# A change to a kernel

A Trainium2 kernel in raw Bass. Each change is traced through the code before it is run; then its result is given, and at the end why.

## The inputs

From the reference program:

~~~python
kernel_name = 'mk_prb_d1_jaxref_r8_3b51a7'
_drawn_inputs = setup_inputs
def setup_inputs(seed: int=0):
    np.random.seed(seed)
    _w = jnp.asarray
    def _L0_attn_setup():
        import jax, jax.numpy as jnp
        import numpy as np
        B, S, D, H = (2, 256, 256, 16)
        HD = D // H
        key = jax.random.key(seed)
        ks = jax.random.split(key, 5)
        scale = 0.02
        return {'hidden_states': jax.random.normal(ks[0], (B, S, D), dtype=jnp.float32), 'Wqkv_w': jax.random.normal(ks[1], (3 * D, D), dtype=jnp.float32) * scale, 'Wqkv_b': jax.random.normal(ks[2], (3 * D,), dtype=jnp.float32) * scale, 'out_w': jax.random.normal(ks[3], (D, D), dtype=jnp.float32) * scale, 'out_b': jax.random.normal(ks[4], (D,), dtype=jnp.float32) * scale}
    _L0_attn_in = _L0_attn_setup()
    def _L0_ffn_setup():
        import jax, jax.numpy as jnp
        import numpy as np
        CAP_FACTOR = 1.25
        MIN_CAPACITY = 4
        def _capacity(num_tokens, num_experts):
            cap = int(np.floor(CAP_FACTOR * num_tokens / num_experts))
            cap += cap % 2
            return max(cap, MIN_CAPACITY)
        key = jax.random.key(seed)
        k1, k2, k3, k4 = jax.random.split(key, 4)
        B, S, H, I, E = (4, 256, 256, 1024, 8)
        inputs = jax.random.normal(k1, (B, S, H), dtype=jnp.float32)
        gate_weight = jax.random.normal(k2, (E, H), dtype=jnp.float32) * np.sqrt(0.1 / H)
        wi = jax.random.normal(k3, (E, H, I), dtype=jnp.float32) * np.sqrt(0.1 / H)
        wo = jax.random.normal(k4, (E, I, H), dtype=jnp.float32) * np.sqrt(0.1 / I)
        return {'inputs': inputs, 'gate_weight': gate_weight, 'wi': wi, 'wo': wo}
    _L0_ffn_in = _L0_ffn_setup()
    _d = {'L0_attn_hidden_states': _L0_attn_in['hidden_states'], 'L0_attn_Wqkv_w': _L0_attn_in['Wqkv_w'], 'L0_attn_Wqkv_b': _L0_attn_in['Wqkv_b'], 'L0_attn_out_w': _L0_attn_in['out_w'], 'L0_attn_out_b': _L0_attn_in['out_b'], 'L0_ffn_gate_weight': _L0_ffn_in['gate_weight'], 'L0_ffn_wi': _L0_ffn_in['wi'], 'L0_ffn_wo': _L0_ffn_in['wo']}
    _x0 = _d['L0_attn_hidden_states']
    _d['L0_attn_hidden_states'] = jax.random.normal(jax.random.fold_in(jax.random.key(seed), 1), (4, 512, 256), dtype=_x0.dtype)
    del _x0
    return _d
def setup_inputs(seed=0):
    import zlib
    import numpy as np
    out = dict(_drawn_inputs(seed))
    spreads = {}
    factors = {'L0_attn_Wqkv_w': 8.0,
     'L0_attn_Wqkv_b': 7.451,
     'L0_attn_out_w': 5.837,
     'L0_attn_out_b': 12.34,
     'L0_ffn_gate_weight': 5.624,
     'L0_ffn_wi': 5.288,
     'L0_ffn_wo': 5.146}
    for name, (base, spread) in spreads.items():
        noise = np.random.default_rng([zlib.crc32(name.encode()), seed]).standard_normal(out[name].shape)
        drawn = base * np.exp(spread * noise) if base else spread * noise
        out[name] = jnp.asarray(drawn.astype(out[name].dtype))
    for name, factor in factors.items():
        out[name] = (out[name] * factor).astype(out[name].dtype)
    return out
~~~

## The kernel

This version passes the check below. Parts that the changes do not touch are left out, as marked.

~~~python
from contextlib import ExitStack
import concourse.bass as bass
from concourse import mybir
F32 = mybir.dt.float32
F32R = mybir.dt.float32r
BF16 = mybir.dt.bfloat16
I32 = mybir.dt.int32
ALU = mybir.AluOpType
ACT = mybir.ActivationFunctionType
AX_X = mybir.AxisListType.X
P = 128
HIGH, LOW = 0, 1
Q_TERMS = (HIGH, LOW, HIGH)
K_TERMS = (HIGH, HIGH, LOW)
def before(index, limit):
    return index < limit if isinstance(index, int) else True
def after(index, limit):
    return index > limit if isinstance(index, int) else True
def transformer_block(nc, x_in, wqkv_in, bqkv_in, wo_in, bo_in, gate_in, wi_in, wout_in, out):
    B, S, D = x_in.shape
    T = B * S
    NT = T // P
    TB = S // P
    KT = D // P
    H = 16
    HD = D // H
    E, _, FF = wi_in.shape
    CAP = int(1.25 * T / E)
    CAP += CAP % 2
    FT = FF // P
    HALF = FT // 2
    SLOTS = E * CAP
    EPS = 1e-5
    SCALE = float(HD) ** -0.5
    NTERM = len(Q_TERMS)
    MAX_ROW = NTERM * HD
    ROWS = MAX_ROW + 2
    HALF_ROWS = P // 2
    HG = 4
    HP = HG // 2
    BP = H // 2
# ... lines 42 to 48 stand in the diff
    ROUTE_TILES = (NT // 2, NT)
    ROUTE_BANK = 3
    ROW_BANKS = (0, 4)
    QK_BANKS = (4, 5, 2)
    QK_FIRST = 3
    RAW_AT = (5, 7, 9, 11)
    LOW_AT = (12, 14)
    XT_BANKS = (0, 4, 0, 0)
    HIDDEN_BANKS = (0, 6)
    SPARE_BANK = 4
    STACK = BP * S
# ... lines 60 to 66 stand in the diff
            return ctx.enter_context(nc.semaphore(name))
        base = (nc.sbuf_base + 31) // 32 * 32
        ARENA = 206 * 1024
        ctx.enter_context(nc.sbuf_tensor("arena", [P, ARENA // 4], F32))
        cursor = [0]
        def place(name, shape, dtype, at=None):
            size = 2 if dtype == BF16 else 4
            for n in shape[1:]:
                size *= n
            size = (size + 31) // 32 * 32
            offset = cursor[0] if at is None else at
            tensor = nc.alloc_sbuf_tensor_at(name, shape, dtype, offset=base + offset)
            if at is None:
                cursor[0] += size
                assert cursor[0] <= ARENA, (name, cursor[0])
            return tensor, offset + size
        def new(name, shape, dtype):
            return place(name, shape, dtype)[0]
        acc = new("acc", [P, NT, D], F32)
        xn = new("xn", [P, NT, D], F32)
        vg = new("vg", [P, NT, VG], F32)
        woT_h = new("woT_h", [P, KT, D], F32R)
        woT_l = new("woT_l", [P, KT, D], F32R)
        r_stack = cursor[0]
# ... lines 91 to 96 stand in the diff
        wo_h, at = place("wo_h", [P, FT, D], F32R, at)
        wo_l, at = place("wo_l", [P, FT, D], F32R, at)
# ... lines 99 to 104 stand in the diff
        r_weights = cursor[0]
        wT_h = new("wT_h", [P, KT, 2 * D + VG], F32R)
        wT_l = new("wT_l", [P, KT, 2 * D + VG], F32R)
        w_rows = new("w_rows", [P, 3 * KT, D], F32)
        woT = place("woT", [P, KT, D], F32, r_weights + 2 * KT * (2 * D + VG) * 4)[0]
        xd_odd, at = place("xd_odd", [P, 3, D], F32, r_weights)
        g32, at = place("g32", [P, 2, 2, CAP], F32, at)
        assert at <= r_weights + 2 * KT * (2 * D + VG) * 4
        turned, at = place("turned", [P, S // 32, 32], F32, r_weights)
        ctx_sb, at = place("ctx_sb", [P, S // 32, 32], F32, at)
        ctxT, at = place("ctxT", [P, S], F32, at)
        ctxT_h, at = place("ctxT_h", [P, S], F32R, at)
        vslot, at = place("vslot", [P, 2, TB, HG, 32], F32, at)
        assert at <= r_weights + 2 * KT * (2 * D + VG) * 4
        mrow, at = place("mrow", [32, 2, P], F32R, r_weights + 2 * KT * (2 * D + VG) * 4 + KT * D * 4)
        negm, at = place("negm", [P, 2, HG * TB], F32, at)
        mpart, at = place("mpart", [P, 2, HG, 2, TB], F32R, at)
        rsum, at = place("rsum", [P, 2, S // 32], F32, at)
        assert at <= cursor[0]
        ctxT_l, at = place("ctxT_l", [P, S], F32R, cursor[0])
        prj, at = place("prj", [P, 2, S], F32, at)
        raw_wi = new("raw_wi", [P, KT, FF], F32)
        raw_wo = new("raw_wo", [P, FT, D], F32)
        zeros = place("zeros", [P, D], F32, cursor[0])[0]
        xd_even = new("xd_even", [P, 3, D], F32)
        xd = (xd_even, xd_odd)
        gate_rows = place("gate_rows", [E, D], F32, cursor[0])[0]
        xdT_h = new("xdT_h", [P, KT, CAP], F32R)
# ... lines 133 to 139 stand in the diff
        y_rows = new("y_rows", [P, 3, D], F32)
        bvb, at = place("bvb", [P, KT, P], F32, r_rows)
        assert at <= cursor[0]
        ident = new("ident", [P, P], F32)
        ones_r = new("ones_r", [2, S], F32)
        earlier = new("earlier", [P, P], BF16)
# ... lines 146 to 148 left out
        m_i = place("m_i", [P, NT * E], I32, r_probs)[0]
        m_low = place("m_low", [P, NT * E], I32, r_probs + 4 * NT * E)[0]
        m_same = place("m_same", [P, NT * E], F32, r_probs + 8 * NT * E)[0]
        m_later = place("m_later", [P, NT * E], F32, r_probs + 12 * NT * E)[0]
# ... lines 153 to 176 left out
        ps = ctx.enter_context(nc.psum_tensor("ps", [P, 8, 512], F32))
        parts_d = nc.dram_tensor("parts_scratch", [B, 2, 2, D, S], F32).ap()
        xd_d = nc.dram_tensor("slots_scratch", [SLOTS + T, D], F32).ap()
        yd_d = nc.dram_tensor("expert_rows_scratch", [SLOTS, D], F32).ap()
        d_x = [sem(f"d_x{b}") for b in range(B)]
        d_w, d_small, d_zero = sem("d_w"), sem("d_small"), sem("d_zero")
        s_const, s_pool, s_warm = sem("s_const"), sem("s_pool"), sem("s_warm")
        s_ln, s_var, s_root, s_xn = sem("s_ln"), sem("s_var"), sem("s_root"), sem("s_xn")
        s_wT, s_wTh, s_wTl = sem("s_wT"), sem("s_wTh"), sem("s_wTl")
        s_xT, s_xTh, s_xTl = sem("s_xT"), sem("s_xTh"), sem("s_xTl")
        s_v, s_vg = sem("s_v"), sem("s_vg")
# ... lines 188 to 194 stand in the diff
        d_raw = [sem(f"d_raw{k}") for k in range(4)]
        w_hi = [sem(f"w_hi{k}") for k in range(4)]
        w_lo = [sem(f"w_lo{k}") for k in range(4)]
        s_yhalf = sem("s_yhalf")
        s_xdT0, s_xdh0, s_xdl0 = sem("s_xdT0"), sem("s_xdh0"), sem("s_xdl0")
        d_xd, s_xdT, s_xdh, s_xdl = [sem(f"d_xd{n}") for n in range(4)], sem("s_xdT"), sem("s_xdh"), sem("s_xdl")
        s_h, s_gelu, s_gh, s_gl = sem("s_h"), sem("s_gelu"), sem("s_gh"), sem("s_gl")
        s_y, s_yT, s_yb, s_yr, d_y = sem("s_y"), sem("s_yT"), sem("s_yb"), sem("s_yr"), sem("d_y")
        d_gather = [sem(f"d_gather{b}") for b in range(B)]
        s_wy, s_comb = sem("s_wy"), sem("s_comb")
        d_stack = [sem(f"d_stack{n}") for n in range(4)]
        d_ones = [sem("d_ones0"), sem("d_ones1")]
        s_vz, s_vslot = sem("s_vz"), sem("s_vslot")
        s_smax, s_red, s_mhi, s_msplit = sem("s_smax"), sem("s_red"), sem("s_mhi"), sem("s_msplit")
        s_mT, s_mev = sem("s_mT"), sem("s_mev")
        d_mrow = [sem("d_mrow0"), sem("d_mrow1")]
        s_st, s_exp, s_pv = sem("s_st"), sem("s_exp"), sem("s_pv")
        s_pt, s_rs, s_ctx = sem("s_pt"), sem("s_rs"), sem("s_ctx")
        s_cT, s_cTh, s_cTl, s_prj = sem("s_cT"), sem("s_cTh"), sem("s_cTl"), sem("s_prj")
        s_last_pt, s_last_rs = sem("s_last_pt"), sem("s_last_rs")
        s_last_ctx, s_last_cT = sem("s_last_ctx"), sem("s_last_cT")
        s_last_op, s_last_acc = sem("s_last_op"), sem("s_last_acc")
        s_woh, s_wol = sem("s_woh"), sem("s_wol")
        s_op, s_acc, d_out = sem("s_op"), sem("s_acc"), sem("d_out")
# ... lines 219 to 244 left out
        def row_bank(e):
            return ROW_BANKS[1] if after(e, 0) else ROW_BANKS[0]
        def back_bank(e):
            return SPARE_BANK if e < E - 1 else 6
        def max_bank(g):
            return 7 if g else SPARE_BANK
        def first_pair(g):
            return g % GPB // 2 * HG + g % 2
        def head_pair(g, pr, half, is_k, rows):
            lo = half * HALF_ROWS
            return stack[lo:lo + rows, g // GPB % 2, int(is_k), first_pair(g) + 2 * pr, :]
# ... lines 256 to 258 left out
        assert FIRST_OF[E] == 16
        def wait_used(eng, k, e):
            if k < 2:
                eng.wait_ge(s_h, HALF * e + 2 * (k + 1))
            else:
                eng.wait_ge(s_yhalf if k == 2 else s_y, e + 1)
        def rows_sem(e):
            return d_xd[e if e < 2 else 2 + e % 2]
        def load_rows(eng, e):
            rows = xd[e % 2]
            if e == 2:
# ... lines 270 to 279 stand in the diff
        @block.sync
        def _(sp):
            for b in range(B):
                if b == 2:
                    sp.wait_ge(d_w, 16 * LOADS_W)
                sp.dma_start(acc[:, b * TB:(b + 1) * TB, :], x_tiles[b]).then_inc(d_x[b], 16)
            def load_piece(k, e):
                if after(e, 0):
                    sp.wait_ge(w_lo[k], e)
                if k < 2:
                    src = wi_flat[:, bass.ds(e * KT, KT), (k % 2) * HALF * P:(k % 2 + 1) * HALF * P]
                else:
                    src = wout_flat[:, bass.ds(e * FT + (k % 2) * HALF, HALF), :]
# ... lines 293 to 301 stand in the diff
            for n in range(N_QK):
                b, m = divmod(n, QK_TILES)
                sp.wait_ge(s_lo, n + 1)
# ... lines 305 to 311 stand in the diff
                    load_piece(WEIGHTS_BEHIND.index(n), 1)
            def expert(e):
                if before(e, E - 2):
                    load_rows(sp, e + 2)
                if after(e, 0):
                    store_rows(e - 1)
                if after(e, 0) and before(e, E - 1):
# ... lines 319 to 325 left out
            def load_max(g):
                sp.wait_ge(s_mev, g + 1)
                for pr in range(HP):
                    for half in range(2):
                        row = half * HALF_ROWS + MAX_ROW
                        dst = stack[row:row + 2, g // GPB % 2, 0, first_pair(g) + 2 * pr, :].rearrange("r (i t) -> r i t", t=P)
                        at = 2 * TB * (HP * half + pr)
                        sp.dma_start(dst.bitcast(F32), mrow[at:at + 2 * TB, g % 2, :].bitcast(F32)).then_inc(d_mrow[g % 2], 16)
            load_max(0)
            store_rows(E - 1)
            for g in range(1, GROUPS):
                load_max(g)
                if g % GPB == 3 and g > GPB:
                    b = g // GPB - 1
                    sp.wait_ge(s_acc, 4 * b + 4)
                    sp.dma_start(out_tiles[b], acc[:, b * TB:(b + 1) * TB, :]).then_inc(d_out, 16)
            for n, (first, end) in enumerate(LAST_PIECES):
                sp.wait_ge(s_last_acc, n + 1)
                sp.dma_start(out_tiles[B - 1][:, first:end, :], acc[:, (B - 1) * TB + first:(B - 1) * TB + end, :]).then_inc(d_out, 16)
            sp.wait_ge(d_out, 16 * (B - 1 + len(LAST_PIECES)))
        @block.gpsimd
        def _(pool):
            pool.memset(ident[:], 0.0).then_inc(s_pool, 1)
# ... lines 349 to 351 left out
            pool.affine_select(out=ident[:], in_=ident[:], compare_op=ALU.not_equal, fill=1.0, base=0,
# ... lines 353 to 358 left out
            for e in range(E):
                pool.memset(descend[:, e:e + 1], float(E - e)).then_inc(s_const, 1)
                pool.memset(starts[:, e:e + 1], float(e * CAP)).then_inc(s_const, 1)
            pool.iota(m_i[:], [[1, NT * E]], base=0, channel_multiplier=-1).then_inc(s_const, 1)
# ... lines 363 to 370 stand in the diff
                           zeros[:, :].unsqueeze(1).to_broadcast([P, per, D])).then_inc(d_zero, 16)
            def split_low(k, e):
                pool.wait_ge(w_hi[k], e + 1)
                pool.tensor_tensor(piece(k, wi_l, wo_l), piece(k, raw_wi, raw_wo), piece(k, wi_h, wo_h).bitcast(F32),
                                   ALU.subtract).then_inc(w_lo[k], 1)
            pool.wait_ge(d_zero, 16)
            for t in range(NT):
# ... lines 378 to 381 left out
                pool.indirect_dma_start(out=xd_d, out_offset=bass.IndirectOffsetOnAxis(ap=to_slot[:, t:t + 1], axis=0),
                                        in_=xn[:, t, :], in_offset=None).then_inc(d_scatter, 16)
            def split_output_weights():
                pool.wait_ge(s_bvp, 1)
                pool.tensor_copy(woT_h[:], woT[:]).then_inc(s_woh, 1)
                pool.wait_ge(s_woh, 1)
                pool.tensor_tensor(woT_l[:], woT[:], woT_h[:].bitcast(F32), ALU.subtract).then_inc(s_wol, 1)
                pool.wait_ge(s_wol, 1)
# ... lines 390 to 397 stand in the diff
                b = p // 2
                for which in sides:
                    for r, part in enumerate((Q_TERMS, K_TERMS)[which]):
                        src = parts_d[b, which, part][p % 2 * P:(p % 2 + 1) * P, :].rearrange(
                            "(h m c) s -> h c m s", h=2, c=HD)
                        for half in range(2):
                            lo = half * HALF_ROWS
                            dst = stack[lo + r:lo + MAX_ROW:NTERM, b % 2, which, p % 2 * HG:(p % 2 + 1) * HG, :]
                            pool.dma_start(dst.bitcast(F32), src[half]).then_inc(d_stack[p % 4], 16)
            def load_ones(b):
                for half in range(2):
                    lo = half * HALF_ROWS + MAX_ROW
                    pool.dma_start(stack[lo:lo + 2, b % 2, 1, :, :].bitcast(F32), ones_r[:].unsqueeze(1).to_broadcast([2, BP, S])
# ... lines 411 to 416 left out
            def add_bias(b):
                pool.wait_ge(s_bias, 1)
                pool.wait_ge(s_comb, b + 1)
                tiles = slice(b * TB, (b + 1) * TB)
                pool.tensor_tensor(acc[:, tiles, :], acc[:, tiles, :], bias[:, :].unsqueeze(1).to_broadcast([P, TB, D]),
                                   ALU.add).then_inc(s_xb, 1)
            def split_max(g):
# ... lines 424 to 430 left out
                pool.tensor_tensor(mpart[:, u, :, 1, :], maxima, mpart[:, u, :, 0, :].bitcast(F32), ALU.subtract
                                   ).then_inc(s_msplit, 1)
            def copy_v(g):
# ... lines 434 to 436 left out
                b, c = divmod(g, GPB)
                src = vg[:, b * TB:(b + 1) * TB, c // 2 * P:(c // 2 + 1) * P].rearrange("p t (j u c) -> p u t j c", u=2, c=HD)
                pool.tensor_copy(vslot[:, u, :, :, u * HD:(u + 1) * HD], src[:, u]).then_inc(s_vslot, 1)
            def normalise(g):
# ... lines 441 to 444 left out
                cols = slice(u * HD, (u + 1) * HD)
                pool.tensor_tensor(ctx_sb[:, :, cols], turned[:, :, cols], rsum[:, u].unsqueeze(2).to_broadcast([P, S // 32, HD]),
                                   ALU.mult).then_inc(s_ctx, 1)
            def context_low(q):
                pool.wait_ge(s_cTh, q + 1)
                pool.tensor_tensor(ctxT_l[:], ctxT[:], ctxT_h[:].bitcast(F32), ALU.subtract).then_inc(s_cTl, 1)
            expert(0)
            for n in range(4):
                pool.wait_ge(d_parts[n], 16)
            split_output_weights()
            pool.memset(vslot[:], 0.0).then_inc(s_vz, 1)
# ... lines 456 to 461 stand in the diff
                if e in (4, 5):
                    load_stack(1, (e - 4,))
                if e == 2:
                    pool.memset(vslot[:, 0, :, :, HD:HD + 1], 1.0).then_inc(s_vz, 1)
# ... lines 466 to 472 left out
            def gather(b):
                for t in range(b * TB, (b + 1) * TB):
                    pool.indirect_dma_start(out=y_tok[:, t, :], out_offset=None, in_=yd_d,
                                            in_offset=bass.IndirectOffsetOnAxis(ap=from_slot[:, t:t + 1], axis=0)
                                            ).then_inc(d_gather[b], 16)
            def combine(b):
                tiles = slice(b * TB, (b + 1) * TB)
                pool.wait_ge(d_gather[b], 16 * TB)
                pool.tensor_tensor(y_tok[:, tiles, :], y_tok[:, tiles, :],
                                   weight[:, tiles].unsqueeze(2).to_broadcast([P, TB, D]), ALU.mult).then_inc(s_wy, 1)
                pool.wait_ge(s_wy, b + 1)
                pool.tensor_tensor(acc[:, tiles, :], acc[:, tiles, :], y_tok[:, tiles, :], ALU.add).then_inc(s_comb, 1)
            def accumulate(q, half):
# ... lines 486 to 490 left out
                tiles = acc[:, q // 2 * TB + 2 * half:q // 2 * TB + 2 * half + 2, :]
                pool.tensor_tensor(tiles, prj[:, half, :].rearrange("p (i d) -> p i d", i=2), tiles, ALU.add
# ... lines 493 to 496 left out
                pool.wait_ge(d_parts[n], 16)
            load_stack(2)
            load_ones(1)
            for g in range(GROUPS):
# ... lines 501 to 507 stand in the diff
                    context_low(p - 1)
                if g in GATHER_AT:
                    gather(GATHER_AT.index(g))
                if u == 0 and 3 <= p + 2 < PAIRS:
# ... lines 512 to 530 left out
        def _(act):
# ... lines 532 to 546 left out
            def tokens_high(b):
                act.wait_ge(s_xT, b + 1)
                act.activation(xT_h[:, b, :, :], ps[:, XT_BANKS[b]:XT_BANKS[b] + 2, :], ACT.Copy).then_inc(s_xTh, 1)
            act.activation(warm[:], warm[:], ACT.Sqrt)
            root(0)
            for n, (dst, src) in enumerate(weight_banks()):
                act.wait_ge(s_wT, n + 1)
                act.activation(dst, src, ACT.Copy).then_inc(s_wTh, 1)
# ... lines 555 to 562 left out
            def split_high(k, e):
                act.wait_ge(d_raw[k], 16 * e + 16)
                if after(e, 0):
                    wait_used(act, k, e - 1)
                act.activation(piece(k, wi_h, wo_h), piece(k, raw_wi, raw_wo), ACT.Copy).then_inc(w_hi[k], 1)
            def values_out(t):
                act.wait_ge(s_v, t + 1)
                act.activation(vg[:, t, :], ps[:, 6 + t % 2, 0:VG], ACT.Copy).then_inc(s_vg, 1)
            def parts_high(n):
# ... lines 572 to 574 left out
                act.activation(parts[:, n % RING, HIGH, :], ps[:, QK_BANKS[n % 3], :], ACT.Identity,
# ... lines 576 to 587 left out
            act.activation(woT[:], ps[:, 2, :].rearrange("p (k d) -> p k d", k=KT), ACT.Copy).then_inc(s_wTh, 1)
# ... lines 589 to 591 left out
            values_out(2 * TB + 2)
            values_out(2 * TB + 3)
            parts_high(2)
            for t in range(3 * TB, NT):
                values_out(t)
# ... lines 597 to 610 stand in the diff
                    split_high(RAW_AT.index(n), 0)
            first_rows_high()
            def turn_max(g):
                act.wait_ge(s_mT, g + 1)
                act.activation(mrow[:, g % 2, :], ps[0:32, max_bank(g), 0:P], ACT.Copy).then_inc(s_mev, 1)
            def gelu(e, j):
                n = HALF * e + j
                pair = ps[:, HIDDEN_BANKS[j % 2]:HIDDEN_BANKS[j % 2] + 2, 0:CAP]
                act.wait_ge(s_h, n + 1)
# ... lines 620 to 631 stand in the diff
                    if j == 0 and after(e, 0):
                        split_high(3, e)
                if before(e, E - 1):
                    rows_high(e + 1)
                    split_high(0, e + 1)
                    split_high(1, e + 1)
                    split_high(2, e + 1)
                else:
                    turn_max(0)
                    act.wait_ge(s_index, 2)
                    act.activation(t_b[:], t_a[:], ACT.Exp).then_inc(s_exp8, 1)
# ... lines 643 to 649 stand in the diff
                act.wait_ge(s_cT, q + 1)
                if q > 0:
                    act.wait_ge(s_op, 2 * q)
                act.activation(ctxT_h[:], ctxT[:], ACT.Copy).then_inc(s_cTh, 1)
            def take_projected(q, half):
# ... lines 655 to 657 left out
                act.activation(prj[:, half, :], ps[:, 7, :], ACT.Copy).then_inc(s_prj, 1)
# ... lines 659 to 681 left out
        def _(dve):
# ... lines 683 to 696 left out
            def normalise_tokens(b):
                dve.wait_ge(s_root, b + 1)
                chain(ln, s_ln, dve.reciprocal(rstd[:, b, :], vare[:, b, :]))
                for t in range(TB):
                    last = dve.tensor_scalar(xn[:, b * TB + t, :], acc[:, b * TB + t, :], mv[:, b, t, 0:1],
                                             rstd[:, b, t:t + 1], ALU.subtract, ALU.mult)
# ... lines 703 to 720 left out
            def weights_low(n):
                dst, src, high = banks[n]
                dve.wait_ge(s_wTh, n + 1)
                dve.tensor_tensor(dst, src, high.bitcast(F32), ALU.subtract).then_inc(s_wTl, 1)
            def tokens_low(b):
                dve.wait_ge(s_xTh, b + 1)
                dve.tensor_tensor(xT_l[:, b, :, :], ps[:, XT_BANKS[b]:XT_BANKS[b] + 2, :],
                                  xT_h[:, b, :, :].bitcast(F32), ALU.subtract).then_inc(s_xTl, 1)
# ... lines 729 to 732 left out
            def per_tile(column, tiles):
                return column[:, tiles].unsqueeze(2).to_broadcast([P, tiles.stop - tiles.start, E])
# ... lines 735 to 738 left out
            def choose_experts(r):
# ... lines 740 to 745 left out
                chain(route, s_route, dve.tensor_tensor(a, logits, per_tile(c_a, new), ALU.subtract))
# ... lines 747 to 750 left out
            def tile_counts(r):
                rows = ROUTE_TILES[r] * E
                dve.wait_ge(s_count, r + 1)
                dve.tensor_copy(countsb[0:rows, :], ps[0:rows, ROUTE_BANK, 256:256 + P]).then_inc(s_countb, 1)
            def slots(r):
# ... lines 756 to 765 left out
                chain(route, s_route, dve.tensor_tensor(d, a, dump[:, new], ALU.subtract))
                chain(route, s_route, dve.scalar_tensor_tensor(out=d, in0=b, scalar=float(CAP), in1=d,
                                                               op0=ALU.is_lt, op1=ALU.mult))
                dve.tensor_tensor(to_slot[:, new], d, dump[:, new], ALU.add).then_inc(s_index, 1)
            def split_low(k, e):
                dve.wait_ge(w_hi[k], e + 1)
# ... lines 772 to 785 stand in the diff
                                         scalar=b_cols[:, n % QK_TILES:n % QK_TILES + 1],
                                         in1=parts[:, n % RING, HIGH, :].bitcast(F32), op0=ALU.add, op1=ALU.subtract
                                         ).then_inc(s_lo, 1)
            statistics(2)
            tokens_low(1)
# ... lines 791 to 813 left out
            def reduce_max(g, c):
# ... lines 815 to 818 left out
                dve.tensor_reduce(negm[:, g % 2, c:HG * TB:8], ps[:, slot:slot + 2, :], AX_X, ALU.max,
                                  negate=True).then_inc(s_red, 1)
            def weights_of_tokens():
                chain(route, s_route, dve.tensor_scalar(keep[:], c_b[:], float(CAP), None, ALU.is_lt))
                dve.tensor_tensor(from_slot[:], c_c[:], keep[:], ALU.mult).then_inc(s_index, 1)
                dve.wait_ge(s_exp8, 1)
                chain(route, s_route, dve.tensor_reduce(c_a[:], t_b[:], AX_X, ALU.add))
                chain(route, s_route, dve.reciprocal(weight[:], c_a[:]))
                dve.tensor_tensor(weight[:], weight[:], keep[:], ALU.mult).then_inc(s_index, 1)
# ... lines 828 to 844 stand in the diff
                if before(e, E - 1):
                    rows_low(e + 1)
                    split_low(0, e + 1)
                    split_low(1, e + 1)
# ... lines 849 to 853 left out
            def turn_out(g):
# ... lines 855 to 860 left out
                sums = turned[:, :, 0] if u else turned[:, :, HD]
# ... lines 862 to 893 left out
            for n, (first, end) in enumerate(LAST_PIECES):
                col = slice(first * P, end * P)
                blocks = slice(first * P // 32, end * P // 32)
# ... lines 897 to 901 left out
                dve.tensor_tensor(ctx_sb[:, blocks, HD:], turned[:, blocks, HD:],
                                  rsum[:, 1, blocks].unsqueeze(2).to_broadcast([P, (end - first) * TB, HD]), ALU.mult
# ... lines 904 to 906 left out
            for n, (first, end) in enumerate(LAST_PIECES):
                dve.wait_ge(s_last_op, n + 1)
                dve.wait_ge(s_acc, 2 * PAIRS - 4)
                tiles = acc[:, (B - 1) * TB + first:(B - 1) * TB + end, :]
                dve.tensor_tensor(tiles, ps[:, LAST_BANKS[first]:LAST_BANKS[end - 1] + 1, 0:D], tiles, ALU.add).then_inc(s_last_acc, 1)
        @block.tensor
        def _(pe):
            pe.wait_ge(s_const, 3)
            def keep_warm(products, bank):
                for _ in range(products):
                    pe.matmul(ps[:, bank, 0:P], onesb[:], onesb[:], start=True, stop=True)
            keep_warm(92, 0)
            def turn(dst, src, identity):
                return pe.transpose(dst, src, identity)
# ... lines 921 to 925 left out
            def turn_tokens(b):
# ... lines 927 to 929 left out
                for kt in range(KT):
                    for t in range(TB):
                        last = turn(ps[:, XT_BANKS[b] + kt, t * P:(t + 1) * P], xn[:, b * TB + t, kt * P:(kt + 1) * P], ident[:])
                last.then_inc(s_xT, 1)
            pe.wait_ge(d_w, 16 * LOADS_W)
            for kt in range(KT):
                k = slice(kt * P, (kt + 1) * P)
                for m in range(2):
                    turn(ps[:, 4 + kt, m * P:(m + 1) * P], w_rows[:, 4 + m, k], ident[:])
                turn(ps[:, 4 + kt, 2 * P:2 * P + E], gate_rows[:, k], ident[0:E, 0:E]).then_inc(s_wT, 1)
            turn_tokens(0)
            for kt in range(KT):
                k = slice(kt * P, (kt + 1) * P)
                for m in range(4):
                    last = turn(ps[:, 2 + kt, m * P:(m + 1) * P], w_rows[:, m, k], ident[:])
                last.then_inc(s_wT, 1)
            turn(ps[:, 7, 0:3 * KT], b_rows[:], ident[0:3 * KT, 0:3 * KT]).then_inc(s_wT, 1)
            def turn_output_weights():
                pe.wait_ge(s_wTl, 3)
                for kt in range(KT):
                    for m in range(KT):
                        last = turn(ps[:, 2, kt * D + m * P:kt * D + (m + 1) * P], wo_rows[:, m, kt * P:(kt + 1) * P], ident[:])
                last.then_inc(s_wT, 1)
            hot = onehb[:].rearrange("p t e -> p (t e)")
            def count(r):
                rows = ROUTE_TILES[r] * E
                pe.wait_ge(s_oneh, r + 1)
                pe.matmul(ps[0:rows, ROUTE_BANK, 256:256 + P], hot[:, 0:rows], onesb[:], start=True, stop=True
                          ).then_inc(s_count, 1)
            def rank(r):
                rows = ROUTE_TILES[r] * E
                pe.wait_ge(s_countb, r + 1)
                pe.wait_ge(s_mask, 5)
                new = slice(ROUTE_TILES[r - 1] * E if r else 0, rows)
                pe.matmul(ps[:, ROUTE_BANK, new], earlier[:], hot[:, new], start=True, stop=False)
                pe.matmul(ps[:, ROUTE_BANK, new], countsb[0:rows, :], tiles_before[0:rows, new],
                          start=False, stop=True).then_inc(s_rank, 1)
            def values(b, tiles):
                pe.wait_ge(s_xTl, b + 1)
                for i in tiles:
# ... lines 970 to 1009 left out
            def project_bias():
                pe.wait_ge(s_vg, NT)
                pe.wait_ge(s_wTh, 6)
                pe.wait_ge(s_bvb, KT)
                for kt in range(KT):
# ... lines 1015 to 1037 stand in the diff
                    count(1)
                    queries_keys(n, range(1, KT))
                    rank(1)
                else:
                    queries_keys(n)
# ... lines 1043 to 1047 left out
            def turn_max(g):
                pe.wait_ge(s_msplit, g + 1)
                turn(ps[0:2 * HG * TB, max_bank(g), 0:P], mpart[:, g % 2].rearrange("p j r t -> p (j r t)").bitcast(F32), ident[:]
                     ).then_inc(s_mT, 1)
            def row_maxima(g, c, bank):
                pr, t = divmod(c, TB)
                for half in range(2):
                    last = pe.matmul(ps[:, bank + half, :], head_pair(g, pr, half, False, MAX_ROW)[:, t * P:(t + 1) * P],
                                     head_pair(g, pr, half, True, MAX_ROW), start=True, stop=True)
                last.then_inc(s_smax, 1)
            def first_max(n, e):
# ... lines 1059 to 1062 left out
                if n % 2:
                    pe.wait_ge(s_gelu, HALF * e + HALF)
                    pe.wait_ge(s_gh, HALF * e + HALF)
                elif e < E - 1:
                    pe.wait_ge(s_xdl, e + 1)
                else:
                    pe.wait_ge(s_mev, 1)
                row_maxima(*divmod(n, 8), FIRST_BANKS[n % 2])
            def turn_back(e):
                pe.wait_ge(s_yT, e + 1)
                if e < E - 1:
# ... lines 1074 to 1084 stand in the diff
                    n = HALF * e + i // 2
                    if i % HALF == 0:
                        pe.wait_ge(w_lo[i // HALF], e + 1)
                    if i == 0 and after(e, 0):
                        pe.wait_ge(s_xdl, e)
                    if i == 2 and e == 0:
                        pe.wait_ge(s_bias, 1)
                    if i % 2 == 0 and after(n, 1):
                        pe.wait_ge(s_gelu, n - 1)
                        pe.wait_ge(s_gh, n - 1)
                    if i == 2 and FIRST_OF[e]:
                        pe.wait_ge(s_red, FIRST_OF[e])
                    for kt in range(KT):
                        if i == 0 and e == 0:
                            pe.wait_ge(s_xdl0, kt + 1)
                        col = slice(i * P, (i + 1) * P)
                        last = product(ps[:, HIDDEN_BANKS[i // 2 % 2] + i % 2, 0:CAP], (wi_h[:, kt, col], wi_l[:, kt, col]),
                                       (xdT_h[:, kt, :], xdT_l[:, kt, :]), kt == 0, kt == KT - 1)
                    if i % 2:
                        last.then_inc(s_h, 1)
                    if i == 2 and after(e, 0):
# ... lines 1106 to 1108 left out
                else:
                    pe.wait_ge(s_yr, 2 * E - 2)
                    turn_max(0)
                if after(e, 0):
                    pe.wait_ge(s_yT, e)
                for i in range(FT):
                    if i % HALF == 0:
                        pe.wait_ge(w_lo[2 + i // HALF], e + 1)
                    if i % 2 == 0:
                        pe.wait_ge(s_gl, HALF * e + i // 2 + 1)
# ... lines 1119 to 1125 stand in the diff
                        last.then_inc(s_y, 1)
                    if i in max_at:
                        for n in range(2):
                            first_max(FIRST_OF[e] + 2 * max_at.index(i) + n, e)
            for e in range(E):
                expert(e)
            pe.wait_ge(s_gelu, HALF * E)
            pe.wait_ge(s_gh, HALF * E)
# ... lines 1134 to 1136 left out
            def free_slot(at):
                if at == 1:
                    pe.wait_ge(s_yT, E)
# ... lines 1140 to 1157 left out
            def weigh(g, st, half=None):
                u = g % 2
                pe.wait_ge(s_exp, 8 * g + HP * st + HP)
                if st == 0:
# ... lines 1162 to 1164 left out
                    else:
                        pe.wait_ge(s_yr, 2 * E)
                col = slice(0, S) if half is None else slice(half * S // 2, (half + 1) * S // 2)
# ... lines 1168 to 1174 left out
            def weigh_last(st, half):
# ... lines 1176 to 1181 left out
                col = slice(half * S // 2, (half + 1) * S // 2)
# ... lines 1183 to 1189 left out
            def project(q, half, bank=7):
                for i in range(2):
                    col = slice((2 * half + i) * P, (2 * half + i + 1) * P)
                    last = product(ps[:, bank, i * D:(i + 1) * D], (ctxT_h[:, col], ctxT_l[:, col]),
                                   (woT_h[:, q % 2, :], woT_l[:, q % 2, :]), True, True)
                last.then_inc(s_op, 1)
            for g in range(MAXED):
# ... lines 1197 to 1201 left out
                if g == GPB:
# ... lines 1203 to 1215 left out
                if g + 1 < GROUPS:
# ... lines 1217 to 1220 left out
                    if g == 0:
                        pe.wait_ge(s_yr, 2 * E)
# ... lines 1223 to 1302 left out
~~~

## The check

Each version is built for the chip and then run in the instruction-level simulator with its race detector on. The run must end, and the outputs must be finite and agree with the reference within bounds. A version can fail by a data race, a semaphore race, a deadlock, NaN or inf, wrong values, a read of memory that it has not written, or a refusal by the build. The simulator fills memory that was never written with NaN and refuses most reads of bytes that still belong to an earlier tile.

## Change 1, to the kernel above

~~~diff
--- before.py
+++ after.py
@@ -42,7 +42,9 @@
     GROUPS = B * H // HG
     PAIRS = GROUPS // 2
     GPB = H // HG
-    ROW_TILES = [(r, min(P, CAP - r)) for r in range(0, CAP, P)]
+    WHOLE = CAP // P * P
+    REST = CAP - WHOLE
+    ROW_DMAS = 1 + KT
     VG = D + E
     QK_TILES = 2 * KT
     RING = 8
@@ -60,7 +62,7 @@
     WEIGHTS_BEHIND = (9, 10, 12, 13)
     GATHER_AT = (1, 5, 9, 12)
     COMBINE_AT = (3, 7, 11, 13)
-    assert S == 4 * P and D == 2 * P and FT == 8 and len(ROW_TILES) == 3 and GPB == 4 and HG * HD * 2 == P
+    assert S == 4 * P and D == 2 * P and FT == 8 and WHOLE == KT * P and KT * REST == P and GPB == 4 and HG * HD * 2 == P
     ctx = ExitStack()
     with ctx:
         def sem(name):
@@ -91,6 +93,8 @@
         stack = new("stack", [P, 2, 2, BP, S], F32R)
         xT_h, at = place("xT_h", [P, B, KT, S], F32R, r_stack)
         xT_l, at = place("xT_l", [P, B, KT, S], F32R, at)
+        hidden_first, end = place("hidden_first", [P, FT, 2, CAP], F32R, r_stack)
+        assert end <= at
         r_second = r_stack + 8 * STACK
         wi_h, at = place("wi_h", [P, KT, FF], F32R, r_second)
         wi_l, at = place("wi_l", [P, KT, FF], F32R, at)
@@ -99,6 +103,7 @@
         assert at == r_second + 8 * STACK
         r_probs = cursor[0]
         hidden, end = place("hidden", [P, FT, 2, CAP], F32R, r_probs)
+        inner = [hidden_first] + [hidden] * (E - 1)
         parts, at = place("parts", [P, RING, 2, S], F32R, r_probs)
         probs, cursor[0] = place("probs", [P, TB, HG, S], F32, r_probs)
         assert max(at, end) <= cursor[0]
@@ -133,7 +138,7 @@
         xdT_l = new("xdT_l", [P, KT, CAP], F32R)
         wo_rows = new("wo_rows", [P, KT, D], F32)
         r_yT = cursor[0]
-        yT = new("yT", [P, KT, CAP], F32)
+        yT = new("yT", [P, KT * CAP], F32)
         t_c, at = place("t_c", [P, NT, E], F32, r_yT)
         assert at <= cursor[0]
         r_rows = cursor[0]
@@ -188,7 +193,7 @@
         s_mask, s_count, s_countb = sem("s_mask"), sem("s_count"), sem("s_countb")
         s_route, s_exp8, s_oneh, s_rank = sem("s_route"), sem("s_exp8"), sem("s_oneh"), sem("s_rank")
         s_index = sem("s_index")
-        d_scatter, s_pad = sem("d_scatter"), sem("s_pad")
+        d_scatter = sem("d_scatter")
         s_bvb, s_bvp, s_bias, s_xb = sem("s_bvb"), sem("s_bvp"), sem("s_bias"), sem("s_xb")
         s_qk, s_hi, s_lo = sem("s_qk"), sem("s_hi"), sem("s_lo")
         d_parts = [sem(f"d_parts{n}") for n in range(RING)]
@@ -270,10 +275,11 @@
                 eng.wait_ge(s_xdT0, KT)
             elif after(e, 2):
                 eng.wait_ge(s_xdT, e - 2)
-            eng.dma_start(rows[:, 0:2, :], xd_d[bass.ds(e * CAP, 2 * P), :].rearrange("(t p) d -> p t d", p=P)
+            eng.dma_start(rows[:, 0:2, :], xd_d[bass.ds(e * CAP, WHOLE), :].rearrange("(t p) d -> p t d", p=P)
                           ).then_inc(rows_sem(e), 16)
-            eng.dma_start(rows[0:CAP - 2 * P, 2, :], xd_d[bass.ds(e * CAP + 2 * P, CAP - 2 * P), :]
-                          ).then_inc(rows_sem(e), 16)
+            for kt in range(KT):
+                eng.dma_start(rows[kt * REST:(kt + 1) * REST, 2, 0:P],
+                              xd_d[bass.ds(e * CAP + WHOLE, REST), kt * P:(kt + 1) * P]).then_inc(rows_sem(e), 16)
         LOADS_W, LOADS_SMALL = 4, 1
         STACK_LOADS = 4 * NTERM
         block = ctx.enter_context(nc.Block())
@@ -293,9 +299,11 @@
                 sp.dma_start(piece(k, raw_wi, raw_wo), src).then_inc(d_raw[k], 16)
             def store_rows(e):
                 sp.wait_ge(s_yr, 2 * e + 2)
-                sp.dma_start(yd_d[bass.ds(e * CAP, 2 * P), :].rearrange("(t p) d -> p t d", p=P), y_rows[:, 0:2, :]
+                sp.dma_start(yd_d[bass.ds(e * CAP, WHOLE), :].rearrange("(t p) d -> p t d", p=P), y_rows[:, 0:2, :]
                              ).then_inc(d_y, 16)
-                sp.dma_start(yd_d[bass.ds(e * CAP + 2 * P, CAP - 2 * P), :], y_rows[0:CAP - 2 * P, 2, :]).then_inc(d_y, 16)
+                for kt in range(KT):
+                    sp.dma_start(yd_d[bass.ds(e * CAP + WHOLE, REST), kt * P:(kt + 1) * P],
+                                 y_rows[kt * REST:(kt + 1) * REST, 2, 0:P]).then_inc(d_y, 16)
             sp.wait_ge(d_zero, 16)
             for k in range(4):
                 load_piece(k, 0)
@@ -305,7 +313,7 @@
                 if n == RING:
                     sp.wait_ge(d_scatter, 16 * NT)
                     load_rows(sp, 0)
-                    sp.wait_ge(rows_sem(0), 32)
+                    sp.wait_ge(rows_sem(0), 16 * ROW_DMAS)
                 dst = parts_d[b, m // KT].rearrange("c (m p) s -> p c m s", p=P)[:, :, m % KT, :]
                 sp.dma_start(dst, parts[:, n % RING, :, :].bitcast(F32)).then_inc(d_parts[n % RING], 16)
                 if n in WEIGHTS_BEHIND:
@@ -363,8 +371,6 @@
             pool.iota(dump_i[:], [[P, NT]], base=SLOTS, channel_multiplier=1).then_inc(s_const, 1)
             pool.wait_ge(s_const, 3 + 2 * E + 2)
             pool.wait_ge(s_pool, 4)
-            pool.memset(xd_even[CAP - 2 * P:P, 2, :], 0.0).then_inc(s_pad, 1)
-            pool.wait_ge(s_pad, 1)
             pool.wait_ge(d_x[B - 1], 16)
             per = SLOTS // P
             pool.dma_start(xd_d[0:SLOTS, :].rearrange("(p r) d -> p r d", r=per),
@@ -390,8 +396,6 @@
             pool.wait_ge(d_scatter, 16 * NT)
             pool.wait_ge(s_qk, N_QK)
             load_rows(pool, 1)
-            pool.memset(xd_odd[CAP - 2 * P:P, 2, :], 0.0).then_inc(s_pad, 1)
-            pool.wait_ge(s_pad, 2)
             split_low(2, 0)
             split_low(3, 0)
             def load_stack(p, sides=(0, 1)):
@@ -456,6 +460,7 @@
             for e in range(1, E - 1):
                 expert(e)
                 if e in (1, 2):
+                    pool.wait_ge(s_y, 1)
                     load_stack(0, (e - 1,))
                 if e == 2:
                     load_ones(0)
@@ -501,7 +506,7 @@
                 p, u = divmod(g, 2)
                 if g == 1:
                     pool.wait_ge(s_index, 4)
-                    pool.wait_ge(d_y, 32 * E)
+                    pool.wait_ge(d_y, 16 * ROW_DMAS * E)
                 if u == 0 and g > 0:
                     normalise(g - 1)
                 if u == 1 and p >= 1:
@@ -597,14 +602,20 @@
             act.activation(warm[:], warm[:], ACT.Gelu)
             act.wait_ge(s_wTh, 6)
             def first_rows_high():
-                for kt in range(KT):
-                    act.wait_ge(s_xdT0, kt + 1)
-                    act.activation(xdT_h[:, kt, :], ps[:, row_bank(0) + kt, 0:CAP], ACT.Copy).then_inc(s_xdh0, 1)
+                bank = row_bank(0)
+                act.wait_ge(s_xdT0, 1)
+                act.activation(xdT_h[:, 0, :], ps[:, bank, 0:CAP], ACT.Copy).then_inc(s_xdh0, 1)
+                act.wait_ge(s_xdT0, 2)
+                act.activation(xdT_h[:, 1, 0:WHOLE], ps[:, bank + 1, 0:WHOLE], ACT.Copy)
+                act.activation(xdT_h[:, 1, WHOLE:], ps[:, bank, CAP:CAP + REST], ACT.Copy).then_inc(s_xdh0, 1)
             def rows_high(e):
                 act.wait_ge(s_xdT, e)
                 if after(e, 0):
                     wait_used(act, 1, e - 1)
-                act.activation(xdT_h[:], ps[:, row_bank(e):row_bank(e) + 2, 0:CAP], ACT.Copy).then_inc(s_xdh, 1)
+                bank = row_bank(e)
+                act.activation(xdT_h[:, :, 0:WHOLE], ps[:, bank:bank + KT, 0:WHOLE], ACT.Copy)
+                act.activation(xdT_h[:, :, WHOLE:], ps[:, bank, WHOLE:WHOLE + P].rearrange("p (k r) -> p k r", k=KT), ACT.Copy
+                               ).then_inc(s_xdh, 1)
             for n in range(QK_FIRST, N_QK):
                 parts_high(n)
                 if n in RAW_AT:
@@ -620,12 +631,12 @@
                 if after(n, 1):
                     act.wait_ge(s_gl, n - 1)
                 act.activation(g32[:, j % 2, :, :], pair, ACT.Gelu).then_inc(s_gelu, 1)
-                if after(e, 0):
+                if e > 1:
                     wait_used(act, 2 + j // 2, e - 1)
-                else:
+                if e == 1:
                     act.wait_ge(d_parts[j], 16 * (N_QK // RING))
                     act.wait_ge(d_parts[j + 1], 16 * (N_QK // RING))
-                act.activation(hidden[:, 2 * j:2 * j + 2, HIGH, :], pair, ACT.Gelu).then_inc(s_gh, 1)
+                act.activation(inner[e][:, 2 * j:2 * j + 2, HIGH, :], pair, ACT.Gelu).then_inc(s_gh, 1)
             def expert(e):
                 for j in range(HALF):
                     gelu(e, j)
@@ -643,7 +654,8 @@
                 act.wait_ge(s_y, e + 1)
                 if after(e, 0):
                     act.wait_ge(s_yb, e)
-                act.activation(yT[:], ps[:, 2:4, 0:CAP], ACT.Copy).then_inc(s_yT, 1)
+                act.activation(yT[:, 0:KT * WHOLE].rearrange("p (k r) -> p k r", k=KT), ps[:, 2:4, 0:WHOLE], ACT.Copy)
+                act.activation(yT[:, KT * WHOLE:].rearrange("p (k r) -> p k r", k=KT), ps[:, 2:4, WHOLE:CAP], ACT.Copy).then_inc(s_yT, 1)
             for e in range(E):
                 expert(e)
             def take_context(q):
@@ -772,14 +784,19 @@
                 dve.tensor_tensor(piece(k, wi_l, wo_l), piece(k, raw_wi, raw_wo), piece(k, wi_h, wo_h).bitcast(F32),
                                   ALU.subtract).then_inc(w_lo[k], 1)
             def first_rows_low():
-                for kt in range(KT):
-                    dve.wait_ge(s_xdh0, kt + 1)
-                    dve.tensor_tensor(xdT_l[:, kt, :], ps[:, row_bank(0) + kt, 0:CAP], xdT_h[:, kt, :].bitcast(F32), ALU.subtract
-                                      ).then_inc(s_xdl0, 1)
+                bank = row_bank(0)
+                dve.wait_ge(s_xdh0, 1)
+                dve.tensor_tensor(xdT_l[:, 0, :], ps[:, bank, 0:CAP], xdT_h[:, 0, :].bitcast(F32), ALU.subtract).then_inc(s_xdl0, 1)
+                dve.wait_ge(s_xdh0, 2)
+                dve.tensor_tensor(xdT_l[:, 1, 0:WHOLE], ps[:, bank + 1, 0:WHOLE], xdT_h[:, 1, 0:WHOLE].bitcast(F32), ALU.subtract)
+                dve.tensor_tensor(xdT_l[:, 1, WHOLE:], ps[:, bank, CAP:CAP + REST], xdT_h[:, 1, WHOLE:].bitcast(F32), ALU.subtract
+                                  ).then_inc(s_xdl0, 1)
             def rows_low(e):
                 dve.wait_ge(s_xdh, e)
-                dve.tensor_tensor(xdT_l[:], ps[:, row_bank(e):row_bank(e) + 2, 0:CAP], xdT_h[:].bitcast(F32), ALU.subtract
-                                  ).then_inc(s_xdl, 1)
+                bank = row_bank(e)
+                dve.tensor_tensor(xdT_l[:, :, 0:WHOLE], ps[:, bank:bank + KT, 0:WHOLE], xdT_h[:, :, 0:WHOLE].bitcast(F32), ALU.subtract)
+                dve.tensor_tensor(xdT_l[:, :, WHOLE:], ps[:, bank, WHOLE:WHOLE + P].rearrange("p (k r) -> p k r", k=KT),
+                                  xdT_h[:, :, WHOLE:].bitcast(F32), ALU.subtract).then_inc(s_xdl, 1)
             def parts_low(n):
                 dve.wait_ge(s_hi, n + 1)
                 dve.scalar_tensor_tensor(out=parts[:, n % RING, LOW, :], in0=ps[:, QK_BANKS[n % 3], :],
@@ -828,17 +845,17 @@
             def rows_back(e):
                 dve.wait_ge(s_yb, e + 1)
                 if after(e, 0):
-                    dve.wait_ge(d_y, 32 * e)
+                    dve.wait_ge(d_y, 16 * ROW_DMAS * e)
                 bank = back_bank(e)
                 dve.tensor_copy(y_rows[:, 0:2, :], ps[:, bank, :].rearrange("p (t d) -> p t d", d=D)).then_inc(s_yr, 1)
-                dve.tensor_copy(y_rows[0:CAP - 2 * P, 2, :], ps[0:CAP - 2 * P, bank + 1, 0:D]).then_inc(s_yr, 1)
+                dve.tensor_copy(y_rows[:, 2, 0:P], ps[:, bank + 1, 0:P]).then_inc(s_yr, 1)
             def expert(e):
                 for j in range(HALF):
                     n = HALF * e + j
                     dve.wait_ge(s_gelu, n + 1)
                     dve.wait_ge(s_gh, n + 1)
                     tiles = slice(2 * j, 2 * j + 2)
-                    dve.tensor_tensor(hidden[:, tiles, LOW, :], g32[:, j % 2, :, :], hidden[:, tiles, HIGH, :].bitcast(F32),
+                    dve.tensor_tensor(inner[e][:, tiles, LOW, :], g32[:, j % 2, :, :], inner[e][:, tiles, HIGH, :].bitcast(F32),
                                       ALU.subtract).then_inc(s_gl, 1)
                     if j == 0 and after(e, 0):
                         rows_back(e - 1)
@@ -1015,23 +1032,23 @@
                     last = pe.matmul(ps[:, 7, 0:D], bvb[:, kt, :], woT[:, kt, :], start=kt == 0, stop=kt == KT - 1)
                 last.then_inc(s_bvp, 1)
             def turn_first_rows():
-                pe.wait_ge(s_pad, 1)
-                pe.wait_ge(rows_sem(0), 32)
+                pe.wait_ge(rows_sem(0), 16 * ROW_DMAS)
                 for kt in range(KT):
-                    for r, (at, _) in enumerate(ROW_TILES):
-                        last = turn(ps[:, row_bank(0) + kt, at:at + P], xd[0][:, r, kt * P:(kt + 1) * P], ident[:])
+                    for r in range(2):
+                        last = turn(ps[:, row_bank(0) + kt, r * P:(r + 1) * P], xd[0][:, r, kt * P:(kt + 1) * P], ident[:])
+                    if kt == 0:
+                        last = turn(ps[:, row_bank(0), WHOLE:WHOLE + P], xd[0][:, 2, 0:P], ident[:])
                     last.then_inc(s_xdT0, 1)
             def turn_rows(e):
-                pe.wait_ge(rows_sem(e), 32 * max(e // 2, 1))
+                pe.wait_ge(rows_sem(e), 16 * ROW_DMAS * max(e // 2, 1))
                 if e == 1:
-                    pe.wait_ge(s_pad, 2)
                     pe.wait_ge(s_lo, N_QK)
                 if e > 1:
                     pe.wait_ge(s_yr, 2 * e - 2)
                 for kt in range(KT):
-                    for r, (at, _) in enumerate(ROW_TILES):
-                        last = turn(ps[:, row_bank(e) + kt, at:at + P], xd[e % 2][:, r, kt * P:(kt + 1) * P], ident[:])
-                last.then_inc(s_xdT, 1)
+                    for r in range(2):
+                        turn(ps[:, row_bank(e) + kt, r * P:(r + 1) * P], xd[e % 2][:, r, kt * P:(kt + 1) * P], ident[:])
+                turn(ps[:, row_bank(e), WHOLE:WHOLE + P], xd[e % 2][:, 2, 0:P], ident[:]).then_inc(s_xdT, 1)
             for n in range(QK_FIRST, N_QK):
                 if n == QK_FIRST + 1:
                     queries_keys(n, range(1))
@@ -1074,11 +1091,11 @@
                     pe.wait_ge(s_xdl, e + 1)
                     if FIRST_OF[e + 1]:
                         pe.wait_ge(s_red, FIRST_OF[e + 1])
-                for r, (at, rows) in enumerate(ROW_TILES):
+                for r in range(2):
                     for kt in range(KT):
-                        to = r % 2 * D + kt * P
-                        last = turn(ps[0:rows, back_bank(e) + r // 2, to:to + P], yT[:, kt, at:at + rows], ident[:])
-                last.then_inc(s_yb, 1)
+                        to = r * D + kt * P
+                        turn(ps[:, back_bank(e), to:to + P], yT[:, kt * WHOLE + r * P:kt * WHOLE + (r + 1) * P], ident[:])
+                turn(ps[:, back_bank(e) + 1, 0:P], yT[:, KT * WHOLE:], ident[:]).then_inc(s_yb, 1)
             def expert(e):
                 max_at = FIRST_MAX.get(e, ())
                 for i in range(FT):
@@ -1119,7 +1136,7 @@
                     for m in range(KT):
                         col = slice(m * P, (m + 1) * P)
                         last = product(ps[:, 2 + m, 0:CAP], (wo_h[:, i, col], wo_l[:, i, col]),
-                                       (hidden[:, i, HIGH, :], hidden[:, i, LOW, :]), i == 0, i == FT - 1)
+                                       (inner[e][:, i, HIGH, :], inner[e][:, i, LOW, :]), i == 0, i == FT - 1)
                     if i == HALF - 1:
                         last.then_inc(s_yhalf, 1)
                     if i == FT - 1:
~~~

### Trace

1. Hunks in order.
- Constants: `WHOLE`, `REST`, `ROW_DMAS` replace `ROW_TILES`, and the assert changes.
- `hidden_first` is placed at `r_stack`; `inner` selects it for expert 0.
- `yT` becomes flat. `s_pad` and both pad memsets go.
- `load_rows` and `store_rows` split the last 64 rows into two column halves on partitions 0-63 and 64-127.
- Waits change on `rows_sem` and `d_y`. Pool gains `s_y >= 1` before `load_stack(0, ...)`.
- `first_rows_high`, `first_rows_low`, `rows_high` and `rows_low` read the rest from one bank.
- `gelu` changes its guards. The `yT` copy splits in two.
- `rows_back`, `turn_first_rows`, `turn_rows`, `turn_back` and the down product follow.

2. Numbers. T = 2048 and E = 8, so CAP = int(320.0) = 320, WHOLE = 256, REST = 64, KT = 2 and ROW_DMAS = 3. The assert asks 256 == 2*128 and 2*64 == 128, and both hold. Slot 2 columns 0:128 hold row 256+r, column half kt, at partition kt*64+r. Its transpose puts them at bank column 256 + kt*64 + r. `rearrange("p (k r) -> p k r", k=KT)` reads that layout correctly.

3. Are unwritten bytes read now that the memsets are gone? The two half DMAs fill partitions 0-63 and 64-127 of `[2, 0:P]`, and only `xd[..][:, 2, 0:P]` is turned. Columns 128:256 of slot 2 are never read. Closed by `turn(ps[:, row_bank(e), WHOLE:WHOLE + P], xd[e % 2][:, 2, 0:P], ident[:])`.

4. Row semaphores. Each load adds 3*16 = 48. Experts 0 and 1 use their own semaphores at 48. For d_xd[2], e = 2 waits 48, e = 4 waits 96 and e = 6 waits 144. The e = 4 load first waits `s_xdT >= 2`, which follows the turn that waited for 48, so the counts cannot mix. For `d_y`, rows_back(e) waits 48*e and the gather waits 384 = 8*48. These agree.

5. `hidden_first` takes 8*2*320*4 = 20480 bytes at `r_stack`. It lies over xT_h (16384) and the head of xT_l, inside the 32768 bytes of stack half 0. Can xT still be read? The first write follows `s_h >= 1`, from a matmul later in PE order than the queries, keys and values. The Trainium skill's TensorE page has matmuls complete in program order, so those reads are over.

6. Can `load_stack(0)` overwrite `hidden_first` while expert 0 reads it? Pool now waits `s_y >= 1`, attached to expert 0's last down product. Could that wait hang? Expert 0 needs w_lo[2] and w_lo[3] at 1, and `split_low(2, 0)` and `split_low(3, 0)` precede it on Pool. No cycle appears.

7. Expert 1 is the first to write `hidden`, over parts. Tile pair j covers bytes 5120j to 5120j+5120. With 4096-byte slots that means slots j and j+1: j = 0 gives 0,1 and j = 3 gives 3,4. The waits on d_parts[j] and d_parts[j+1] at 32 match. Expert 1 needs no wait on expert 0's products, which read the other buffer. From e = 2, `wait_used` guards reuse.

8. yT: kt*256 + row for the first 512 elements, then 512 + kt*64 + r. Slices kt*256 + r*128 turn to bank columns r*256 + kt*128. The last 128 elements turn into partitions kt*64+r, which `y_rows[:, 2, 0:P]` takes and the two stores put back at the right columns. `s_yb` guards the overwrite before both copies. Values are right.

9. rows_high(e), e >= 1: both ACT copies precede one `s_xdh` increment, and both DVE subtractions precede one `s_xdl`. The banks are 4 and 5. `turn_back` to bank 4 waits `s_xdl >= e + 1`. Reads and writes of one bank look ordered here.

10. First rows: row_bank(0) = 0. PE puts kt = 0 into bank 0 columns 0:256, the mixed rest into bank 0 columns 256:384, and increments `s_xdT0` to 1. Bank 1 columns 0:256 follow, and it becomes 2. ACT copies bank 0 0:320 and raises s_xdh0 to 1, then reads bank 1, then reads `ps[:, bank, CAP:CAP + REST]`, which is bank 0 again. DVE, at s_xdh0 = 1, reads bank 0 0:320. Does anything hold ACT's third copy until that subtraction ends? ACT waits only `s_xdT0 >= 2`, a PE count. So ACT and DVE may read bank 0, on all quadrants, at the same time. The skill's PSUM page counts two engines reading one bank and quadrant together as a collision, disjoint columns included.

11. Who next writes bank 0? Expert 0 has HIDDEN_BANKS[0] = 0, so i = 0 writes `ps[:, 0, 0:CAP]`. Its waits are `w_lo[0] >= 1` and, inside the kt loop, `pe.wait_ge(s_xdl0, kt + 1)`, that is 1 for kt = 0. s_xdl0 = 1 says only that DVE finished bank 0 0:320. Still outstanding may be ACT's read of bank 0 320:384 and DVE's last subtraction on the same columns, which raises s_xdl0 to 2. PE's three kt = 0 products into bank 0 can therefore run beside both readers.

12. Does another line order them? In the old code kt = 1 lived wholly in bank 1, so the staged wait was sound; now bank 0 holds part of kt = 1. `w_lo[0]` for expert 0 depends on `w_hi[0]`, which ACT produces inside its loop at n = RAW_AT[0] = 5, before `first_rows_high()`. The DVE call sites and the PE lines just before the experts are left out. The printed per-kt wait gives an order only for count 1.

13. Is data destroyed? The product writes columns 0:320 and start clears bits, not data, so 320:384 survives. The fault is concurrent access to one bank and quadrant, not an overwrite. The matmul needs hundreds of nanoseconds, as do ACT's second copy and DVE's two subtractions, so a real overlap is likely.

14. Later items. Transposes are 128x128 fp32 with unit step. ACT and DVE outputs go to SBUF, and DVE has at most one PSUM input in each subtraction. All are legal. The removed `s_pad` waits guarded only the memset bytes, which are now written by the DMAs.

15. Weighing: layout, counts, aliases and queue order close. What stays open is bank 0 in the first expert's rows: PE released by `s_xdl0 >= 1` writes the bank that ACT and DVE still read for kt = 1, and ACT's rest read is unordered with DVE's first subtraction. The forecast is a PSUM bank conflict reported as a race. Doubt remains over the left-out lines and over accesses whose columns are disjoint.

Verdict before the run: it fails with a data race (chance of passing: 22 in 100).

### Result

The version failed with a data race.

~~~text
PsumBankConflict: PSUM bank conflict (core 0): DVE READ(ps) and the earlier Activation READ(ps) both use PSUM bank 0, partitions 0-31, and nothing orders them: the earlier instruction is Activation instruction #62 and engine DVE is only synchronized with Activation instructions through #60.
Prior Instruction I-1063 : ACT Activation out=[dt.float32r@xdT_h_87_set+576:[[640, 128], [1, 64]]] in=[dt.float32@ps_set+320:[[4096, 128], [1, 64]], 0, 1, 0] func=ActivationFunctionType.Copy  update:S[s_xdh0]++1
Current Instruction I-1960 : DVE TensorTensor wait:S[s_xdh0]>=1 out=[dt.float32r@xdT_l_88_set:[[640, 128], [1, 320]]] in=[dt.float32@ps_set:[[4096, 128], [1, 320]], dt.float32@xdT_h_87_set:[[640, 128], [1, 320]]] op=AluOpType.subtract  update:S[s_xdl0]++1
~~~

## Trying a fix

Step 10 found it: Activation #62 (I-1063) reads `ps_set+320` in bank 0, while DVE's I-1960, released by `s_xdh0>=1`, knows only through #60. Count 1 must cover every bank 0 read, on DVE too, because `s_xdl0>=1` releases the PE writes of step 11.

~~~diff
--- before.py
+++ after.py
@@ -605,8 +605,8 @@
                 bank = row_bank(0)
                 act.wait_ge(s_xdT0, 1)
-                act.activation(xdT_h[:, 0, :], ps[:, bank, 0:CAP], ACT.Copy).then_inc(s_xdh0, 1)
+                act.activation(xdT_h[:, 0, :], ps[:, bank, 0:CAP], ACT.Copy)
+                act.activation(xdT_h[:, 1, WHOLE:], ps[:, bank, CAP:CAP + REST], ACT.Copy).then_inc(s_xdh0, 1)
                 act.wait_ge(s_xdT0, 2)
-                act.activation(xdT_h[:, 1, 0:WHOLE], ps[:, bank + 1, 0:WHOLE], ACT.Copy)
-                act.activation(xdT_h[:, 1, WHOLE:], ps[:, bank, CAP:CAP + REST], ACT.Copy).then_inc(s_xdh0, 1)
+                act.activation(xdT_h[:, 1, 0:WHOLE], ps[:, bank + 1, 0:WHOLE], ACT.Copy).then_inc(s_xdh0, 1)
             def rows_high(e):
                 act.wait_ge(s_xdT, e)
@@ -787,8 +787,9 @@
                 bank = row_bank(0)
                 dve.wait_ge(s_xdh0, 1)
-                dve.tensor_tensor(xdT_l[:, 0, :], ps[:, bank, 0:CAP], xdT_h[:, 0, :].bitcast(F32), ALU.subtract).then_inc(s_xdl0, 1)
+                dve.tensor_tensor(xdT_l[:, 0, :], ps[:, bank, 0:CAP], xdT_h[:, 0, :].bitcast(F32), ALU.subtract)
+                dve.tensor_tensor(xdT_l[:, 1, WHOLE:], ps[:, bank, CAP:CAP + REST], xdT_h[:, 1, WHOLE:].bitcast(F32), ALU.subtract
+                                  ).then_inc(s_xdl0, 1)
                 dve.wait_ge(s_xdh0, 2)
-                dve.tensor_tensor(xdT_l[:, 1, 0:WHOLE], ps[:, bank + 1, 0:WHOLE], xdT_h[:, 1, 0:WHOLE].bitcast(F32), ALU.subtract)
-                dve.tensor_tensor(xdT_l[:, 1, WHOLE:], ps[:, bank, CAP:CAP + REST], xdT_h[:, 1, WHOLE:].bitcast(F32), ALU.subtract
+                dve.tensor_tensor(xdT_l[:, 1, 0:WHOLE], ps[:, bank + 1, 0:WHOLE], xdT_h[:, 1, 0:WHOLE].bitcast(F32), ALU.subtract
                                   ).then_inc(s_xdl0, 1)
             def rows_low(e):
~~~

PE finishes the rest's transpose before `s_xdT0` reaches 1, so both bank 0 copies may start then. Count 1 of `s_xdh0` now follows both, and count 1 of `s_xdl0` follows both subtractions, before PE writes bank 0. Count 2 covers bank 1. All totals stay at 2, no wait is added and no increment moves behind another wait, so no deadlock arises. The remaining risk is a fault hidden behind this first stop, such as the `hidden_first` alias. Chance of passing: 86 in 100.

The patched version passed the check.

The run confirms that the two hunks together pass the check; the patched version was not run on a chip. The patch cures the fault: the bank 0 reads on ACT and DVE now come before each count of 1. It moves the hand-over of bank 0 behind one more ACT copy and one more DVE subtraction, and keeps the whole change. No run tested the DVE hunk alone, so the need for it rests on the code.

## Why change 1 failed

The deciding rule is in the message and the skill's PSUM page: two engines may not use one bank and quadrant together, two reads and disjoint columns included. Before the change each `kt` kept to its own bank, so a staged count freed a whole bank.

On a chip an overlap raises `PSUM_COLLISION`, and colliding reads mostly return wrong data. Whether the accesses overlap in this kernel was not run on a chip.

The trace in hindsight. Step 10 decided it: it asks whether anything holds "ACT's third copy until that subtraction ends", and finds only `s_xdT0 >= 2`.

Step 14 is false where it says the memset bytes "are now written by the DMAs". The memsets covered all 256 columns of partitions 64 to 127 in slot 2, and the DMAs write only columns 0:128 there. Step 3 had it right: columns 128:256 are never read.

Step 11's "three kt = 0 products" rests on `product`, which is left out. Step 12 admits left-out call sites. The result settles its doubt for the ACT and DVE pair, and step 15's doubt about disjoint columns.

The second fault, PE writing bank 0 at `s_xdl0` = 1 beside the rest readers, likely stood too, though the message does not name it. The patched version lacks it.

To carry over. When a change moves part of one stage's data into a PSUM bank already handed on by a staged semaphore, list every later access to that bank on each engine, reads included. Check that a wait orders every two of these accesses that come from different engines and share a quadrant, even when the columns are disjoint. Placing them before the increment that releases the next engine is one way.
